# Start-up path reworked: set-up transposes reordered, and the first batch's softplus split differently between the Scalar and Vector engines

A Trainium2 kernel in raw Bass, reviewed for correctness before it was run.

## The reference

~~~python
import numpy as np
import jax
import jax.numpy as jnp
def _softmax(x, axis=-1):
    return jax.nn.softmax(x, axis=axis)
def _gelu(x):
    return jax.nn.gelu(x, approximate=True)
def _silu(x):
    return jax.nn.silu(x)
def _sigmoid(x):
    return jax.nn.sigmoid(x)
def _layernorm(x, axis=-1, eps=1e-05):
    m = jnp.mean(x, axis=axis, keepdims=True)
    v = jnp.var(x, axis=axis, keepdims=True)
    return (x - m) / jnp.sqrt(v + eps)
def _scatter_add(tgt, idx, src, axis=0):
    return tgt.at[idx].add(src)
def _segment_sum(src, seg, n):
    return jax.ops.segment_sum(src, seg, n)
kernel_name = 'mk_adaln_d1_jaxref_r8_a8bb87'
def setup_inputs(seed: int=0):
    np.random.seed(seed)
    _w = jnp.asarray
    def _L0_attn_setup():
        import jax, jax.numpy as jnp
        from jax import lax
        import numpy as np
        import math
        B, L, D_MODEL = (2, 512, 128)
        D_INNER = 2 * D_MODEL
        D_STATE = 16
        D_CONV = 4
        DT_RANK = math.ceil(D_MODEL / 16)
        def _xavier(key, shape):
            fan_out, fan_in = (shape[0], shape[1])
            a = (6.0 / (fan_in + fan_out)) ** 0.5
            return jax.random.uniform(key, shape, jnp.float32, -a, a)
        key = jax.random.key(seed)
        ks = jax.random.split(key, 8)
        conv_w = jnp.zeros((D_INNER, 1, D_CONV), jnp.float32).at[:, 0, -1].set(1.0)
        dt_init = jnp.full((D_INNER,), 0.1, jnp.float32)
        dt_b = dt_init + jnp.log(-jnp.expm1(-dt_init))
        a_init = jnp.tile(jnp.arange(1, D_STATE + 1, dtype=jnp.float32), (D_INNER, 1))
        return {'hidden_states': jax.random.normal(ks[0], (B, L, D_MODEL), jnp.float32), 'in_proj_w': _xavier(ks[1], (2 * D_INNER, D_MODEL)), 'conv_w': conv_w, 'conv_b': jnp.zeros((D_INNER,), jnp.float32), 'x_proj_w': _xavier(ks[2], (DT_RANK + 2 * D_STATE, D_INNER)), 'dt_w': _xavier(ks[3], (D_INNER, DT_RANK)), 'dt_b': dt_b, 'A_log': jnp.log(a_init), 'D': jnp.ones((D_INNER,), jnp.float32), 'out_proj_w': _xavier(ks[4], (D_MODEL, D_INNER))}
    _L0_attn_in = _L0_attn_setup()
    def _L0_ffn_setup():
        import jax, jax.numpy as jnp
        import numpy as np
        D = 128
        H = 256
        E = 8
        TOP_K = 2
        N_SHARED = 1
        B, S = (2, 128)
        key = jax.random.key(seed)
        ks = jax.random.split(key, 12)
        sc = 0.02
        return {'hidden': jax.random.normal(ks[0], (B, S, D), jnp.float32), 'router_w': jax.random.normal(ks[1], (D, E), jnp.float32) * sc, 'router_b': jnp.zeros((E,), jnp.float32), 'sw1': jax.random.normal(ks[2], (D, H), jnp.float32) * sc, 'sb1': jnp.zeros((H,), jnp.float32), 'sw2': jax.random.normal(ks[3], (H, D), jnp.float32) * sc, 'sb2': jnp.zeros((D,), jnp.float32), 'rw1': jax.random.normal(ks[4], (E, D, H), jnp.float32) * sc, 'rb1': jnp.zeros((E, H), jnp.float32), 'rw2': jax.random.normal(ks[5], (E, H, D), jnp.float32) * sc, 'rb2': jnp.zeros((E, D), jnp.float32)}
    _L0_ffn_in = _L0_ffn_setup()
    _L0_c = _w((lambda *s: np.random.randn(*s).astype(np.float32) * 0.05)(8, 128))
    _L0_wmod = _w((lambda *s: np.random.randn(*s).astype(np.float32) * 0.05)(128, 6 * 128) * 128 ** (-0.5))
    _d = {'L0_attn_hidden_states': _L0_attn_in['hidden_states'], 'L0_attn_in_proj_w': _L0_attn_in['in_proj_w'], 'L0_attn_conv_w': _L0_attn_in['conv_w'], 'L0_attn_conv_b': _L0_attn_in['conv_b'], 'L0_attn_x_proj_w': _L0_attn_in['x_proj_w'], 'L0_attn_dt_w': _L0_attn_in['dt_w'], 'L0_attn_dt_b': _L0_attn_in['dt_b'], 'L0_attn_A_log': _L0_attn_in['A_log'], 'L0_attn_D': _L0_attn_in['D'], 'L0_attn_out_proj_w': _L0_attn_in['out_proj_w'], 'L0_ffn_router_w': _L0_ffn_in['router_w'], 'L0_ffn_router_b': _L0_ffn_in['router_b'], 'L0_ffn_sw1': _L0_ffn_in['sw1'], 'L0_ffn_sb1': _L0_ffn_in['sb1'], 'L0_ffn_sw2': _L0_ffn_in['sw2'], 'L0_ffn_sb2': _L0_ffn_in['sb2'], 'L0_ffn_rw1': _L0_ffn_in['rw1'], 'L0_ffn_rb1': _L0_ffn_in['rb1'], 'L0_ffn_rw2': _L0_ffn_in['rw2'], 'L0_ffn_rb2': _L0_ffn_in['rb2'], 'L0_c': _L0_c, 'L0_wmod': _L0_wmod}
    _x0 = _d['L0_attn_hidden_states']
    _d['L0_attn_hidden_states'] = jax.random.normal(jax.random.fold_in(jax.random.key(seed), 1), (8, 512, 128), dtype=_x0.dtype)
    del _x0
    return _d
def reference(L0_attn_hidden_states, L0_attn_in_proj_w, L0_attn_conv_w, L0_attn_conv_b, L0_attn_x_proj_w, L0_attn_dt_w, L0_attn_dt_b, L0_attn_A_log, L0_attn_D, L0_attn_out_proj_w, L0_ffn_router_w, L0_ffn_router_b, L0_ffn_sw1, L0_ffn_sb1, L0_ffn_sw2, L0_ffn_sb2, L0_ffn_rw1, L0_ffn_rb1, L0_ffn_rw2, L0_ffn_rb2, L0_c, L0_wmod):
    def _L0_attn_ref(hidden_states, in_proj_w, conv_w, conv_b, x_proj_w, dt_w, dt_b, A_log, D, out_proj_w):
        import jax, jax.numpy as jnp
        from jax import lax
        import numpy as np
        import math
        B, L, D_MODEL = (2, 512, 128)
        D_INNER = 2 * D_MODEL
        D_STATE = 16
        D_CONV = 4
        DT_RANK = math.ceil(D_MODEL / 16)
        def _xavier(key, shape):
            fan_out, fan_in = (shape[0], shape[1])
            a = (6.0 / (fan_in + fan_out)) ** 0.5
            return jax.random.uniform(key, shape, jnp.float32, -a, a)
        b, l, _ = hidden_states.shape
        d_inner = conv_w.shape[0]
        n = A_log.shape[1]
        dt_rank = dt_w.shape[1]
        d_conv = conv_w.shape[-1]
        xz = hidden_states @ in_proj_w.T
        x, z = jnp.split(xz, 2, axis=-1)
        x_t = x.transpose(0, 2, 1)
        x_conv = lax.conv_general_dilated(x_t, conv_w, window_strides=(1,), padding=[(d_conv - 1, 0)], dimension_numbers=('NCH', 'OIH', 'NCH'), feature_group_count=d_inner) + conv_b[None, :, None]
        x_bld = jax.nn.silu(x_conv).transpose(0, 2, 1)
        xp = x_bld @ x_proj_w.T
        dt, Bm, Cm = jnp.split(xp, [dt_rank, dt_rank + n], axis=-1)
        delta = jax.nn.softplus(dt @ dt_w.T + dt_b)
        A = -jnp.exp(A_log)
        def step(h, inp):
            d_t, u_t, b_t, c_t = inp
            dA = jnp.exp(d_t[..., None] * A)
            h = h * dA + (d_t * u_t)[..., None] * b_t[:, None, :]
            y_t = jnp.einsum('bdn,bn->bd', h, c_t)
            return (h, y_t)
        h0 = jnp.zeros((b, d_inner, n), hidden_states.dtype)
        xs = (delta.transpose(1, 0, 2), x_bld.transpose(1, 0, 2), Bm.transpose(1, 0, 2), Cm.transpose(1, 0, 2))
        _, ys = lax.scan(step, h0, xs)
        y = ys.transpose(1, 0, 2) + x_bld * D
        y = y * jax.nn.silu(z)
        return y @ out_proj_w.T
    def _L0_ffn_ref(hidden, router_w, router_b, sw1, sb1, sw2, sb2, rw1, rb1, rw2, rb2):
        import jax, jax.numpy as jnp
        import numpy as np
        D = 128
        H = 256
        E = 8
        TOP_K = 2
        N_SHARED = 1
        B, S = (2, 128)
        b, s, d = hidden.shape
        T = b * s
        flat = hidden.reshape(T, d)
        router_logits = flat @ router_w + router_b
        router_probs = jax.nn.softmax(router_logits, axis=-1)
        topk_probs, topk_idx = jax.lax.top_k(router_probs, TOP_K)
        weights = jnp.zeros_like(router_probs).at[jnp.arange(T)[:, None], topk_idx].add(topk_probs)
        sh = jax.nn.gelu(flat @ sw1 + sb1, approximate=False)
        shared_out = (sh @ sw2 + sb2) / N_SHARED
        h1 = jax.nn.gelu(jnp.einsum('td,edh->teh', flat, rw1) + rb1[None], approximate=False)
        expert_out = jnp.einsum('teh,ehd->ted', h1, rw2) + rb2[None]
        mixed = jnp.einsum('ted,te->td', expert_out, weights)
        return (shared_out + mixed).reshape(b, s, d)
    x = L0_attn_hidden_states
    mod = (_silu(L0_c) @ L0_wmod).reshape(L0_c.shape[0], 6, 1, -1)
    sa, ca, ga, sb, cb, gb = (mod[:, 0], mod[:, 1], mod[:, 2], mod[:, 3], mod[:, 4], mod[:, 5])
    ga = (2 * (ga >= 0) - 1) * jnp.maximum(jnp.abs(ga), 0.25)
    gb = (2 * (gb >= 0) - 1) * jnp.maximum(jnp.abs(gb), 0.25)
    h = _layernorm(x, axis=-1) * (1 + ca) + sa
    x = x + ga * _L0_attn_ref(h, L0_attn_in_proj_w, L0_attn_conv_w, L0_attn_conv_b, L0_attn_x_proj_w, L0_attn_dt_w, L0_attn_dt_b, L0_attn_A_log, L0_attn_D, L0_attn_out_proj_w)
    h = _layernorm(x, axis=-1) * (1 + cb) + sb
    x = x + gb * _L0_ffn_ref(h, L0_ffn_router_w, L0_ffn_router_b, L0_ffn_sw1, L0_ffn_sb1, L0_ffn_sw2, L0_ffn_sb2, L0_ffn_rw1, L0_ffn_rb1, L0_ffn_rw2, L0_ffn_rb2)
    return x
_drawn_inputs = setup_inputs
def setup_inputs(seed=0):
    import zlib
    import numpy as np
    out = dict(_drawn_inputs(seed))
    spreads = {'L0_attn_conv_b': (0.0, 0.8),
     'L0_attn_dt_b': (-2.252168655395508, 0.6),
     'L0_attn_D': (1.0, 0.6),
     'L0_ffn_router_b': (0.0, 2.0),
     'L0_ffn_sb1': (0.0, 2.0),
     'L0_ffn_sb2': (0.0, 2.0),
     'L0_ffn_rb1': (0.0, 2.0),
     'L0_ffn_rb2': (0.0, 2.0)}
    factors = {'L0_attn_x_proj_w': 8.0,
     'L0_attn_dt_w': 8.0,
     'L0_attn_A_log': 8.0,
     'L0_ffn_router_w': 64.0,
     'L0_ffn_sw1': 48.536,
     'L0_ffn_sw2': 44.24,
     'L0_ffn_rw1': 64.0,
     'L0_ffn_rw2': 64.0}
    for name, (base, spread) in spreads.items():
        noise = np.random.default_rng([zlib.crc32(name.encode()), seed]).standard_normal(out[name].shape)
        drawn = base * np.exp(spread * noise) if base else spread * noise
        out[name] = jnp.asarray(drawn.astype(out[name].dtype))
    for name, factor in factors.items():
        out[name] = (out[name] * factor).astype(out[name].dtype)
    return out
~~~

## The kernel before

This version passed the check below.

Parts that the change does not touch are left out, as marked.

~~~python
from contextlib import ExitStack
import concourse.bass as bass
from concourse import mybir
F32 = mybir.dt.float32
F32R = mybir.dt.float32r
ALU = mybir.AluOpType
ACT = mybir.ActivationFunctionType
AX = mybir.AxisListType
B, L, DM = 8, 512, 128
DI = 2 * DM
NS = 16
R = 8
KC = 4
E, H = 8, 256
P = 128
NT = L // P
Q = DI // P
HQ = H // P
NG = 4
NC = NS // NG
CH = NC * Q
M_UP = (E + 1) * HQ
GROUPS = 2
EG = E // GROUPS
DOWNS = GROUPS * NT
UN = 2 * CH
NU = NG // 2
EPS = 1e-5
GATE_MIN = 0.25
STATE_RING = 4
DECAY_RING = 8
AHEAD = 6
BC_RING = 2
MIX_AT = {8: (0,), 9: (1,), 10: (2,), 11: (3, 4), 12: (5,), 13: (6, 7)}
ROW_RB1, ROW_SB1, ROW_CONVB, ROW_DTB, ROW_D, ROWS = 0, 16, 18, 20, 22, 24
SA, CA, GA, SB, CB, GB = range(6)
# ... lines 37 to 40 left out
def adaln_mamba_moe_kernel(nc, x, in_proj_w, conv_w, conv_b, x_proj_w, dt_w, dt_b, a_log, d_skip,
                           out_proj_w, router_w, router_b, sw1, sb1, sw2, sb2, rw1, rb1, rw2, rb2,
                           cond, wmod, out):
    bc_dram = nc.dram_tensor("bc_rows", [B, 2 * NS, L], F32).ap()
    with ExitStack() as ctx:
        def sb(name, shape, dtype=F32):
            return ctx.enter_context(nc.sbuf_tensor(name, shape, dtype))
        def sem(name):
            return ctx.enter_context(nc.semaphore(name))
# ... lines 50 to 118 left out
        psum = ctx.enter_context(nc.psum_tensor("psum", [P, 8, 512], F32))
        Y = (psum[:, 0, :], psum[:, 1, :])
        IN = psum[:, 2:4, :]
        A = (psum[:, 4, :], psum[:, 5, :])
        OUTP = psum[:, 6, :]
        G_ROWS = psum[:, 6:8, :].rearrange("p a c -> p (a c)")
        MISC = psum[:, 7, :]
        MOD = psum[:, 6, 0:6 * B]
# ... lines 127 to 204 left out
        accT_done = sem("experts_transposed")
        out_done = sem("out_done")
        silu_table = sem("silu_table_loaded")
        exp_table = sem("exp_table_loaded")
        gelu_table = sem("gelu_table_loaded")
        block = ctx.enter_context(nc.Block())
        def units_after(b, u):
            return b.i * UN + (u + 1)
        def unit(u):
            return u // (2 * Q), (u // 2) % Q, NU * (u % 2)
        CONSTS = 8
        EXPERT_LOADS = 8 * 16
        MM_COND, MM_VEC, MM_MOD, MM_TAPS, MM_PROJ = range(1, 6)
        EV_MOD, EV_TAPS, EV_PROJ = range(1, 4)
        def mixed_after(a, j):
            return mixmul_done, DOWNS * a.i + j + 1
        UP_RING = (A[0], A[1], OUTP)
        def is_last(b):
            return isinstance(b.i, int) and b.i == B - 1
        def residual_tile(b):
            return x_sb[:, :, :] if is_last(b) else x1[:, :, :]
        def pipeline(eng, slots, setup=None):
            slots(None, None, None, Batch(0, 0))
            if setup:
                setup()
            slots(None, None, Batch(0, 0), Batch(1, 1))
# ... lines 231 to 239 left out
        def _(sp):
            first = [
                (taps_in, in_raw, in_proj_w.rearrange("(j p) d -> p j d", p=P)),
                (taps_in, conv_raw, conv_w.rearrange("(q p) o k -> p q (o k)", p=P)),
# ... lines 244 to 265 left out
            def load_bc(b, pair):
                slot = pair % BC_RING
                for which, arrived in enumerate((b_in[slot], c_in[slot])):
                    if not (isinstance(b.i, int) and b.i * NC + pair < BC_RING):
                        sp.wait_ge(read_done if which else input_done,
                                   units_after(b, 2 * Q * (pair - BC_RING) + 2 * Q - 1))
                    src = bc_dram[b.i, which * NS + pair * NG:which * NS + (pair + 1) * NG, :]
# ... lines 273 to 311 left out
        def _(pool):
            pool.memset(ident[:, :], 0.0).then_inc(const_made, 1)
            pool.memset(before[:, :, :], 1.0).then_inc(const_made, 1)
            pool.memset(minus_half, -0.5).then_inc(const_made, 1)
# ... lines 316 to 325 left out
            def make_rstd(which, stats, eps_added, done, b):
                pool.wait_ge(stats, b.i + 1)
                pool.tensor_tensor(rstd[:, which, :], mean_var[:, which, :, 1], eps_tile,
                                   ALU.add).then_inc(eps_added, 1)
                pool.wait_ge(eps_added, b.i + 1)
                pool.tensor_tensor(rstd[:, which, :], rstd[:, which, :], minus_half,
                                   ALU.pow).then_inc(done, 1)
            def readout(b, u, paced=True):
                pair, q, first = unit(u)
                if u % (2 * Q) == 0:
                    pool.wait_ge(c_in[pair % BC_RING], b.i * 32 + 16 * (pair // BC_RING + 1))
# ... lines 337 to 339 left out
                pool.tensor_tensor(state[:, u % STATE_RING, :, :], state[:, u % STATE_RING, :, :],
                                   bc[:, pair % BC_RING, 1, first:first + NU, :],
                                   ALU.mult).then_inc(read_done, 1)
            def slots(b, a, n, m):
                if a:
                    readout(a, UN - 1, paced=b is not None)
                for u in range(UN - 1):
                    if b:
                        readout(b, u)
                    if a and u == 2:
                        make_rstd(1, stats2_done, rstd2_eps, rstd2_done, a)
                    if m and u == 5:
                        make_rstd(0, stats_done, rstd_eps, rstd_done, m)
            pipeline(pool, slots)
        @block.tensor
        def _(pe):
            pe.wait_ge(const_made, CONSTS)
            pe.wait_ge(cond_in, 32)
            nc.tensor.transpose(psum[:, 2, 0:B], cond_raw, ident[0:B, 0:B]).then_inc(set_mm, 1)
            pe.wait_ge(vec_in, 6 * 16)
            nc.tensor.transpose(psum[:, 3, 0:ROWS], vec_raw,
                                ident[0:ROWS, 0:ROWS]).then_inc(set_mm, 1)
            def setup():
                pe.wait_ge(cond_silu, 1)
                for j, chunk in enumerate((SA, CA, SB, CB, GA, GB)):
                    last = nc.tensor.matmul(MOD[:, j * B:(j + 1) * B],
                                            wmod_sb[:, chunk * DM:(chunk + 1) * DM], condT,
                                            start=True, stop=True)
                last.then_inc(set_mm, 1)
                pe.wait_ge(raw_ready, 1)
                for q in range(Q):
                    for k in range(KC):
                        last = nc.tensor.transpose(psum[:, 4 + q, k * P:(k + 1) * P],
                                                   conv_in_raw[:, q, k, :], ident[:, :])
                last.then_inc(set_mm, 1)
                pe.wait_ge(proj_in, 4 * 16)
                for q in range(Q):
                    cols = slice(q * P, (q + 1) * P)
                    nc.tensor.transpose(psum[:, 0, cols], in_raw[:, Q + q, :], ident[:, :])
                    nc.tensor.transpose(psum[:, 0, DI + q * P:DI + (q + 1) * P], out_raw[:, cols],
                                        ident[:, :])
                    nc.tensor.transpose(psum[0:2 * NS + R, 1, cols], dt_raw[:, q, :], ident[:, :])
                    last = nc.tensor.transpose(psum[:, 1, DI + q * 64:DI + q * 64 + 2 * NS + R],
                                               xp_raw[:, cols], ident[0:2 * NS + R, 0:2 * NS + R])
                last.then_inc(set_mm, 1)
            def y_start(b):
                if not (isinstance(b.i, int) and b.i == 0):
                    pe.wait_ge(gT_done, b.i)
                pe.wait_ge(skip_done, Q * b.i + Q)
                for q in range(Q):
                    for t in range(NT):
                        last = nc.tensor.matmul(Y[q][:, t * P:(t + 1) * P],
                                                skip[:, q, t * P:(t + 1) * P], ident[:, :],
                                                start=(t == 0), stop=False, is_transpose=True,
                                                skip_group_check=True)
                last.then_inc(skip_acc, 1)
            def y_add(b, u):
                _, q, _ = unit(u)
                pe.wait_ge(read_done, units_after(b, u))
                for s in range(NU):
                    for t in range(NT):
                        last = nc.tensor.matmul(Y[q][:, t * P:(t + 1) * P],
                                                state[:, u % STATE_RING, s, t * P:(t + 1) * P],
                                                ident[:, :], start=False,
                                                stop=(u in (UN - 3, UN - 1) and s == NU - 1),
                                                is_transpose=True, skip_group_check=True)
                last.then_inc(yacc_done, 1)
            def x_transpose(m, n, a):
                pe.wait_ge(xhat_done, m.i + 1)
                if a:
                    pe.wait_ge(w9T_done, a.i + 1)
                elif n:
                    pe.wait_ge(bcdt_done, n.i + 1)
                for t in range(NT):
                    last = nc.tensor.transpose(MISC[:, t * P:(t + 1) * P], x_sb[:, t, :], ident[:, :])
                last.then_inc(xT_done, 1)
            def conv_in(n, q):
                if q == 0:
                    if isinstance(n.i, int) and n.i == 0:
                        pe.wait_ge(set_ev, EV_TAPS)
                    pe.wait_ge(h_done, n.i + 1)
                    if not (isinstance(n.i, int) and n.i < 3):
                        pe.wait_ge(mixmul_done, DOWNS * (n.i - 2))
                    elif n.i > 0:
                        pe.wait_ge(sp_abs, Q * n.i)
                for k in range(KC):
                    last = nc.tensor.matmul(A[q], conv_in_wT[:, q, k, :], h_sb[:, k:k + L],
                                            start=(k == 0), stop=(k == KC - 1))
                last.then_inc(conv_done, 1)
            def z_proj(n, half):
                pe.wait_ge(xb_done, Q * n.i + half + 1)
                if isinstance(n.i, int) and n.i == 0:
                    pe.wait_ge(set_ev, EV_PROJ)
                for t in range(2):
                    rows_of = KC - 1 + (2 * half + t) * P
                    last = nc.tensor.matmul(A[half][:, t * DI:(t + 1) * DI],
                                            h_sb[:, rows_of:rows_of + P],
                                            z_wT[:, :], start=True, stop=True)
                last.then_inc(z_done, 1)
            def x_proj(n):
                pe.wait_ge(xb_done, Q * n.i + Q)
                for q in range(Q):
                    last = nc.tensor.matmul(MISC[0:2 * NS + R, :], xp_wT[:, q, :], du[:, n.p, q, :],
                                            start=(q == 0), stop=(q == Q - 1))
                last.then_inc(xproj_done, 1)
            def dt_proj(n):
                pe.wait_ge(bcdt_done, n.i + 1)
                for q in range(Q):
                    pe.wait_ge(zs_done, 2 * n.i + q + 1)
                    nc.tensor.matmul(A[q], dt_wT[2 * NS:2 * NS + R, q, :],
                                     bcdt[2 * NS:2 * NS + R, :], start=True,
                                     stop=True).then_inc(dt_done, 1)
            def g_transpose(a, n):
                pe.wait_ge(gT_done, a.i + 1)
                if not (isinstance(a.i, int) and a.i == 0):
                    pe.wait_ge(out_done, a.i)
                if n:
                    pe.wait_ge(bcdt_done, n.i + 1)
                else:
                    pe.wait_ge(w9T_done, a.i)
                for q in range(Q):
                    for t in range(NT):
                        last = nc.tensor.transpose(G_ROWS[:, q * L + t * P:q * L + (t + 1) * P],
                                                   gT[:, t, q * P:(q + 1) * P], ident[:, :])
                last.then_inc(g_tr, 1)
# ... lines 465 to 489 left out
            def up(a, n, m):
# ... lines 491 to 507 left out
                nc.tensor.matmul(bank, low, h2_hi[:, :], start=False,
                                 stop=True).then_inc(up_done, 1)
            def weights_transpose(a):
                pe.wait_ge(w9_done, a.i + 1)
# ... lines 512 to 516 left out
            def shared_down(a):
# ... lines 518 to 522 left out
                nc.tensor.matmul(OUTP, down_bias[:, :], w9T[:, :], start=False, stop=False,
                                 skip_group_check=True).then_inc(shared_done, 1)
            def down(a, j):
                group, t = j // NT, j % NT
# ... lines 527 to 614 left out
        def _(act):
# ... lines 616 to 625 left out
            for arrived, dst, src in loads:
                act.dma_start(dst, src).then_inc(arrived, 16)
            act.wait_ge(set_mm, MM_COND)
            nc.scalar.activation(condT, psum[:, 2, 0:B], ACT.Silu).then_inc(cond_silu, 1)
            def setup():
                act.wait_ge(vec_in, 6 * 16)
                nc.scalar.activation(a_neg[:, :, :], a_raw, ACT.Exp).then_inc(a_exp, 1)
            def load_silu_table(n):
# ... lines 634 to 637 left out
            def load_gelu_table(a):
                if not (isinstance(a.i, int) and a.i == 0):
                    act.wait_ge(gelu_table, a.i)
                nc.scalar.activation(table_scratch[:, 2:3], eps_tile[:, 0:1],
                                     ACT.Gelu).then_inc(gelu_table, 1)
            def load_exp_table(a):
                if not (isinstance(a.i, int) and a.i == 0):
                    act.wait_ge(exp_table, a.i)
                nc.scalar.activation(table_scratch[:, 1:2], eps_tile[:, 0:1],
                                     ACT.Exp).then_inc(exp_table, 1)
            def decays(b, u):
                pair, q, first = unit(u)
                r = u % DECAY_RING
                if u == 0:
                    act.wait_ge(delta_done, Q * b.i + Q)
                if not (isinstance(b.i, int) and b.i == 0 and u < DECAY_RING):
                    act.wait_ge(scan_done, units_after(b, u - DECAY_RING))
                for s in range(NU):
                    k = pair * NG + first + s
                    last = nc.scalar.activation(decay[:, r, s, 1:L], delta[:, b.p, q, 1:L], ACT.Exp,
                                                scale=a_neg[:, q, k:k + 1])
                last.then_inc(decay_done, 1)
            def h_rows(n):
                act.wait_ge(xT_done, n.i + 1)
                if not (isinstance(n.i, int) and n.i == 0):
                    act.wait_ge(z_done, 2 * n.i)
                else:
                    act.wait_ge(set_ev, EV_MOD)
                nc.scalar.activation(h_sb[:, KC - 1:KC - 1 + L], MISC, ACT.Identity,
                                     scale=modT[:, 1, bass.ds(n.i, 1)],
                                     bias=modT[:, 0, bass.ds(n.i, 1)]).then_inc(h_done, 1)
            def x_silu(n, q):
                if q == 0 and not (isinstance(n.i, int) and n.i < 2):
                    act.wait_ge(input_done, (n.i - 1) * UN)
                act.wait_ge(conv_done, Q * n.i + q + 1)
                nc.scalar.activation(du[:, n.p, q, :], A[q], ACT.Silu,
                                     bias=vec[:, ROW_CONVB + q:ROW_CONVB + q + 1]
                                     ).then_inc(xb_done, 1)
            def skip_term(n):
                act.wait_ge(delta_done, Q * n.i + Q)
                for q in range(Q):
                    act.wait_ge(xb_done, Q * n.i + q + 1)
                    nc.scalar.activation(skip[:, q, :], du[:, n.p, q, :], ACT.Identity,
                                         scale=vec[:, ROW_D + q:ROW_D + q + 1]).then_inc(skip_done, 1)
            def z_gate(n):
                if not (isinstance(n.i, int) and n.i < 2):
                    act.wait_ge(gT_done, n.i - 1)
                zs = z_silu[:, n.p, :, :].rearrange("p t c -> p (t c)")
                for j in range(2):
                    act.wait_ge(z_done, 2 * n.i + j + 1)
                    nc.scalar.activation(zs[:, j * 512:(j + 1) * 512], A[j],
                                         ACT.Silu).then_inc(zs_done, 1)
            def bcdt_rows(n):
                act.wait_ge(xproj_done, n.i + 1)
                if not (isinstance(n.i, int) and n.i == 0):
                    act.wait_ge(bc_stored, n.i * 16)
                    act.wait_ge(dt_done, Q * n.i)
                nc.scalar.activation(bcdt[:, :], MISC[0:2 * NS + R, :], ACT.Copy).then_inc(bcdt_done, 1)
            def softplus_relu(n):
                for q in range(Q):
                    act.wait_ge(dt_done, Q * n.i + q + 1)
                    nc.scalar.activation(delta[:, n.p, q, :], A[q], ACT.Relu,
                                         bias=vec[:, ROW_DTB + q:ROW_DTB + q + 1]
                                         ).then_inc(sp_relu, 1)
            def softplus_abs(n, a):
                if a:
                    act.wait_ge(oproj_done, a.i + 1)
                elif n.i > 0:
                    act.wait_ge(delta_done, Q * n.i)
                for q in range(Q):
                    act.wait_ge(dt_done, Q * n.i + q + 1)
                    nc.scalar.activation(g_soft[:, q, :], A[q], ACT.Abs,
                                         bias=vec[:, ROW_DTB + q:ROW_DTB + q + 1]
                                         ).then_inc(sp_abs, 1)
            def softplus_exp(n):
# ... lines 713 to 715 left out
            def softplus_log(n):
                act.wait_ge(sp_exp, n.i + 1)
                if not (isinstance(n.i, int) and n.i == 0):
                    act.wait_ge(skip_acc, n.i)
                nc.scalar.activation(skip[:, :, :], g_soft[:, :, :], ACT.Ln,
                                     bias=1.0).then_inc(sp_ln, 1)
            def g_rows(a, n):
                act.wait_ge(g_tr, a.i + 1)
                act.wait_ge(delta_done, Q * a.i + 2 * Q if n or isinstance(a.i, int) and a.i < B - 1
                            else Q * B)
                nc.scalar.activation(g_soft[:, :, :].rearrange("p q t -> p (q t)"), G_ROWS,
                                     ACT.Copy).then_inc(g_done, 1)
# ... lines 728 to 762 left out
            def gelu(a, m):
# ... lines 764 to 767 left out
                nc.scalar.activation(h1[:, m, :], UP_RING[m % 3], ACT.Gelu,
                                     bias=vec[:, bias:bias + 1]).then_inc(gelu_done, 1)
            def slots(b, a, n, m):
                if n:
# ... lines 772 to 788 left out
                if b:
                    decays(b, AHEAD)
                    decays(b, AHEAD + 1)
                if a:
                    router_e(a)
                if b:
                    decays(b, AHEAD + 2)
                    decays(b, AHEAD + 3)
                if a:
                    load_gelu_table(a)
# ... lines 799 to 803 left out
                if b:
                    for u in range(AHEAD + 4, AHEAD + 7):
                        decays(b, u)
                if a:
                    mix_scaled(a, 0)
                    mix_scaled(a, 1)
                if b:
                    for u in range(AHEAD + 7, UN):
                        decays(b, u)
                if a:
                    mix_scaled(a, 2)
                    mix_scaled(a, 3)
                if n:
                    skip_term(n)
                    decays(n, 0)
                if a:
                    mix_scaled(a, 4)
                if n:
                    decays(n, 1)
                if m:
                    h_rows(m)
                if a:
                    mix_scaled(a, 5)
                if n:
                    decays(n, 2)
                if a:
                    mix_scaled(a, 6)
                    mix_scaled(a, 7)
                if n:
                    decays(n, 3)
                if a:
                    acc_rows(a)
                if n:
                    for u in range(4, AHEAD):
                        decays(n, u)
            pipeline(act, slots, setup)
        @block.vector
        def _(dve):
            nc.vector.memset(h_sb[:, 0:KC - 1], 0.0)
            nc.vector.memset(decay[:, :, :, 0:1], 0.0)
            def setup():
                dve.wait_ge(set_mm, MM_VEC)
                nc.vector.tensor_copy(vec[:, :], psum[:, 3, 0:ROWS])
                dve.wait_ge(taps_in, 2 * 16)
                for q in range(Q):
                    for k in range(KC):
                        last = nc.vector.tensor_scalar(conv_in_raw[:, q, k, :], in_raw[:, q, :],
                                                       conv_raw[:, q, k:k + 1], None, ALU.mult)
                last.then_inc(raw_ready, 1)
                dve.wait_ge(set_mm, MM_MOD)
                for j in range(4):
                    last = nc.vector.tensor_scalar(modT[:, j, :], MOD[:, j * B:(j + 1) * B],
                                                   float(j % 2), None, ALU.add)
                last.then_inc(set_ev, 1)
                raw_gates = MOD[:, 4 * B:6 * B].rearrange("p (g b) -> p g b", g=2)
                nc.vector.tensor_scalar(gate_sign[:, :, :], raw_gates, 0.0, 2.0, ALU.is_ge,
                                        ALU.mult).then_inc(gate_steps, 1)
                nc.vector.tensor_scalar(gateT[:, :, :], raw_gates, -1.0, GATE_MIN, ALU.mult,
                                        ALU.max).then_inc(gate_steps, 1)
                dve.wait_ge(gate_steps, 2)
                nc.vector.tensor_tensor(gateT[:, :, :], gateT[:, :, :], raw_gates,
                                        ALU.max).then_inc(gate_steps, 1)
                dve.wait_ge(gate_steps, 3)
                nc.vector.scalar_tensor_tensor(out=gateT[:, :, :], in0=gate_sign[:, :, :],
                                               scalar=-1.0, in1=gateT[:, :, :], op0=ALU.add,
                                               op1=ALU.mult).then_inc(gate_steps, 1)
                dve.wait_ge(set_mm, MM_TAPS)
                for q in range(Q):
                    last = nc.vector.tensor_copy(
                        conv_in_wT[:, q, :, :].rearrange("p k c -> p (k c)"), psum[:, 4 + q, :])
                last.then_inc(set_ev, 1)
                dve.wait_ge(set_mm, MM_PROJ)
                nc.vector.tensor_copy(z_wT[:, :], psum[:, 0, 0:DI])
                nc.vector.tensor_copy(out_wT[:, :, :].rearrange("p q d -> p (q d)"),
                                      psum[:, 0, DI:2 * DI])
                nc.vector.tensor_copy(small_w[0:2 * NS + R, :], psum[0:2 * NS + R, 1, 0:DI])
                for q in range(Q):
                    last = nc.vector.tensor_copy(xp_wT[:, q, :],
                                                 psum[:, 1, DI + q * 64:DI + q * 64 + 2 * NS + R])
                last.then_inc(set_ev, 1)
                dve.wait_ge(a_exp, 1)
                nc.vector.tensor_scalar(a_neg[:, :, :], a_neg[:, :, :], -1.0, None, ALU.mult)
            def stats(n):
                dve.wait_ge(x_in, 16 * n.i + 16)
                for t in range(NT):
                    last = nc.vector.bn_stats(bn[:, t, :], x_sb[:, t, :])
                last.then_inc(bn_done, 1)
                dve.wait_ge(bn_done, n.i + 1)
                nc.vector.memset(pace, 0.0)
                for t in range(NT):
                    last = nc.vector.bn_aggr(mean_var[:, 0, t, :], bn[:, t, :])
                last.then_inc(stats_done, 1)
            def xhat(n):
                dve.wait_ge(rstd_done, n.i + 1)
                for t in range(NT):
                    last = nc.vector.tensor_scalar(x_sb[:, t, :], x_sb[:, t, :],
                                                   mean_var[:, 0, t, 0:1], rstd[:, 0, t:t + 1],
                                                   ALU.subtract, ALU.mult)
                last.then_inc(xhat_done, 1)
            def make_delta(n):
                e = g_soft[:, :, :]
                d = delta[:, n.p, :, :]
                dve.wait_ge(sp_relu, Q * n.i + Q)
                dve.wait_ge(sp_exp, n.i + 1)
                nc.vector.tensor_tensor(d, d, e, ALU.add).then_inc(delta_step, 1)
                dve.wait_ge(delta_step, 3 * n.i + 1)
                dve.wait_ge(sp_ln, n.i + 1)
                nc.vector.tensor_scalar(e, e, 1.0, 1.0, ALU.add,
                                        ALU.subtract).then_inc(delta_step, 1)
                dve.wait_ge(delta_step, 3 * n.i + 2)
                nc.vector.tensor_tensor(d, d, e, ALU.subtract).then_inc(delta_step, 1)
                dve.wait_ge(delta_step, 3 * n.i + 3)
                for q in range(Q):
                    nc.vector.tensor_tensor(delta[:, n.p, q, :], delta[:, n.p, q, :],
                                            skip[:, q, :], ALU.add).then_inc(delta_done, 1)
            def delta_x(n):
                dve.wait_ge(delta_done, Q * n.i + Q)
                dve.wait_ge(xproj_done, n.i + 1)
                dve.wait_ge(skip_done, Q * n.i + Q)
                nc.vector.tensor_tensor(du[:, n.p, :, :], du[:, n.p, :, :], delta[:, n.p, :, :],
                                        ALU.mult).then_inc(du_done, 1)
            def scan_input(b, u):
                pair, q, first = unit(u)
                if u == 0:
                    dve.wait_ge(du_done, b.i + 1)
                if u % (2 * Q) == 0:
                    dve.wait_ge(b_in[pair % BC_RING], b.i * 32 + 16 * (pair // BC_RING + 1))
                if not (isinstance(b.i, int) and b.i == 0 and u == 0):
                    dve.wait_ge(scan_done, units_after(b, u - 1))
                nc.vector.tensor_tensor(IN, bc[:, pair % BC_RING, 0, first:first + NU, :],
                                        du[:, b.p, q:q + 1, :].broadcast_to([P, NU, L]),
                                        ALU.mult).then_inc(input_done, 1)
            def scan(b, u):
                dve.wait_ge(decay_done, units_after(b, u))
                if not (isinstance(b.i, int) and b.i == 0 and u < STATE_RING):
                    dve.wait_ge(yacc_done, units_after(b, u - STATE_RING))
                dve.wait_ge(input_done, units_after(b, u))
                nc.vector.tensor_tensor_scan(
                    state[:, u % STATE_RING, :, :].rearrange("p n t -> p (n t)"),
                    decay[:, u % DECAY_RING, :, :].rearrange("p n t -> p (n t)"),
                    IN.rearrange("p n t -> p (n t)"), 0.0, ALU.mult, ALU.add).then_inc(scan_done, 1)
            def gate_y(a):
                dve.wait_ge(yacc_done, units_after(a, UN - 1))
                dve.wait_ge(zs_done, 2 * a.i + 2)
                if not (isinstance(a.i, int) and a.i == 0):
                    dve.wait_ge(mixT_done, DOWNS * a.i)
                nc.vector.tensor_tensor(
                    gT.rearrange("p t (q c) -> p q t c", q=Q),
                    psum[:, 0:2, :].rearrange("p q (t c) -> p q t c", t=NT),
                    z_silu[:, a.p, :, :].rearrange("p t (q c) -> p q t c", q=Q),
                    ALU.mult).then_inc(gT_done, 1)
            def residual(a):
# ... lines 956 to 958 left out
                nc.vector.tensor_tensor(x1_tile, OUTP.rearrange("p (t d) -> p t d", t=NT), x1_tile,
                                        ALU.add).then_inc(x1_done, 1)
                dve.wait_ge(x1_done, a.i + 1)
                for t in range(NT):
# ... lines 963 to 979 left out
            def logits(a):
# ... lines 981 to 984 left out
                nc.vector.tensor_tensor(lg[:, :, :], MISC[:, 0:NT * E].rearrange("p (t e) -> p t e", t=NT),
                                        router_bias[:, :].unsqueeze(1).broadcast_to([P, NT, E]),
                                        ALU.add).then_inc(lg_step, 1)
                dve.wait_ge(lg_step, 3 * a.i + 1)
                nc.vector.tensor_reduce(rmax, lg[:, :, :], AX.X, ALU.max).then_inc(lg_step, 1)
                dve.wait_ge(lg_step, 3 * a.i + 2)
                nc.vector.tensor_tensor(lg[:, :, :], lg[:, :, :],
                                        rmax.unsqueeze(2).broadcast_to([P, NT, E]),
                                        ALU.subtract).then_inc(lg_step, 1)
            def top2(a):
                k = 8 * a.i
                dve.wait_ge(router_exp, a.i + 1)
                nc.vector.tensor_reduce(rsum, ex[:, :, :], AX.X, ALU.add).then_inc(prob_step, 1)
                dve.wait_ge(prob_step, k + 1)
                nc.vector.reciprocal(rmax, rsum).then_inc(prob_step, 1)
# ... lines 1000 to 1016 left out
                nc.vector.tensor_tensor(gt_eq[:, 0, :, :, :], gt_eq[:, 0, :, :, :],
                                        gt_eq[:, 1, :, :, :], ALU.add).then_inc(prob_step, 1)
                dve.wait_ge(prob_step, k + 7)
                nc.vector.tensor_reduce(rank[:, :, :], gt_eq[:, 0, :, :, :], AX.X,
                                        ALU.add).then_inc(prob_step, 1)
                dve.wait_ge(prob_step, k + 8)
                nc.vector.scalar_tensor_tensor(out=w9[:, :, 0:E], in0=rank[:, :, :], scalar=1.5,
                                               in1=pr[:, :, :], op0=ALU.is_lt,
                                               op1=ALU.mult).then_inc(w9_done, 1)
            def split_up_weights():
                dve.wait_ge(experts_in, EXPERT_LOADS)
                nc.vector.tensor_copy(up_hi[:, :, :], up_raw).then_inc(up_high, 1)
                dve.wait_ge(up_high, 1)
                nc.vector.tensor_tensor(up_lo[:, :, :], up_raw, up_hi[:, :, :].bitcast(F32),
                                        ALU.subtract).then_inc(up_split, 1)
            def split_h2(a):
                dve.wait_ge(h2_high, a.i + 1)
                if not (isinstance(a.i, int) and a.i == 0):
                    dve.wait_ge(up_done, M_UP * a.i)
                nc.vector.tensor_tensor(h2_lo[:, :], h2[:, :], h2_hi[:, :].bitcast(F32),
                                        ALU.subtract).then_inc(h2_split, 1)
            def finish(a):
                dve.wait_ge(accT_done, a.i + 1)
                nc.vector.tensor_tensor(out_sb[:, :, :], OUTP.rearrange("p (t d) -> p t d", t=NT),
                                        residual_tile(a), ALU.add).then_inc(out_done, 1)
            def slots(b, a, n, m):
                if b:
# ... lines 1044 to 1067 left out
                    scan_input(b, 5)
                    scan(b, 5)
                if a:
                    top2(a)
                if b:
                    scan_input(b, 6)
                if m:
                    stats(m)
                if b:
                    scan(b, 6)
                if m:
                    xhat(m)
                if b:
                    scan_input(b, 7)
                    scan(b, 7)
                if n:
                    make_delta(n)
                    if isinstance(n.i, int) and n.i == 0:
                        split_up_weights()
                for u in range(8, UN):
                    if b:
                        scan_input(b, u)
                    if a:
                        if u == UN - 1:
                            finish(a)
                    if b:
                        scan(b, u)
                    if n and u == 12:
                        delta_x(n)
            pipeline(dve, slots, setup)
_INS = ["L0_attn_hidden_states", "L0_attn_in_proj_w", "L0_attn_conv_w", "L0_attn_conv_b",
# ... lines 1099 to 1102 left out
_OUTS = [((B, L, DM), "float32")]
def kernel(**inputs):
# ... lines 1105 to 1110 left out
    for name in _INS:
        a = _np.ascontiguousarray(inputs[name])
        arrays[f"in_{name}_dram"] = a
        args.append(nc.dram_tensor(f"in_{name}_dram", a.shape, _mybir.dt.from_np(a.dtype),
                                   kind="ExternalInput").ap())
    for i, (shape, dtype) in enumerate(_OUTS):
        dt = _mybir.dt.from_np(_np.dtype(dtype))
        args.append(nc.dram_tensor(f"out_{i}_dram", shape, dt, kind="ExternalOutput").ap())
    adaln_mamba_moe_kernel(nc, *args)
    r = _run(nc, [arrays], core_ids=[0])
    return r.results[0]["out_0_dram"]
~~~

## The change

The change shortens the latency before the first scan. The modulation matmuls run as soon as the conditioning vector is ready, and the transposed bias rows move to the end of set-up behind a new event, `EV_VEC`. For batch 0 the relu half of softplus moves from the Scalar engine to the otherwise idle Vector engine. Its rounding correction goes into `gT_mix`, so it need not wait for the logarithm, and the expert-weight split fills the Vector engine's earlier idle time.

~~~diff
--- before.py
+++ after.py
@@ -213,10 +213,10 @@
         def unit(u):
             return u // (2 * Q), (u // 2) % Q, NU * (u % 2)
         CONSTS = 8
         EXPERT_LOADS = 8 * 16
-        MM_COND, MM_VEC, MM_MOD, MM_TAPS, MM_PROJ = range(1, 6)
-        EV_MOD, EV_TAPS, EV_PROJ = range(1, 4)
+        MM_COND, MM_MOD, MM_TAPS, MM_PROJ, MM_VEC = range(1, 6)
+        EV_MOD, EV_TAPS, EV_PROJ, EV_VEC = range(1, 5)
         def mixed_after(a, j):
             return mixmul_done, DOWNS * a.i + j + 1
         UP_RING = (A[0], A[1], OUTP)
         def is_last(b):
@@ -355,18 +355,15 @@
         def _(pe):
             pe.wait_ge(const_made, CONSTS)
             pe.wait_ge(cond_in, 32)
             nc.tensor.transpose(psum[:, 2, 0:B], cond_raw, ident[0:B, 0:B]).then_inc(set_mm, 1)
-            pe.wait_ge(vec_in, 6 * 16)
-            nc.tensor.transpose(psum[:, 3, 0:ROWS], vec_raw,
-                                ident[0:ROWS, 0:ROWS]).then_inc(set_mm, 1)
+            pe.wait_ge(cond_silu, 1)
+            for j, chunk in enumerate((SA, CA, SB, CB, GA, GB)):
+                last = nc.tensor.matmul(MOD[:, j * B:(j + 1) * B],
+                                        wmod_sb[:, chunk * DM:(chunk + 1) * DM], condT,
+                                        start=True, stop=True)
+            last.then_inc(set_mm, 1)
             def setup():
-                pe.wait_ge(cond_silu, 1)
-                for j, chunk in enumerate((SA, CA, SB, CB, GA, GB)):
-                    last = nc.tensor.matmul(MOD[:, j * B:(j + 1) * B],
-                                            wmod_sb[:, chunk * DM:(chunk + 1) * DM], condT,
-                                            start=True, stop=True)
-                last.then_inc(set_mm, 1)
                 pe.wait_ge(raw_ready, 1)
                 for q in range(Q):
                     for k in range(KC):
                         last = nc.tensor.transpose(psum[:, 4 + q, k * P:(k + 1) * P],
@@ -381,8 +378,11 @@
                     nc.tensor.transpose(psum[0:2 * NS + R, 1, cols], dt_raw[:, q, :], ident[:, :])
                     last = nc.tensor.transpose(psum[:, 1, DI + q * 64:DI + q * 64 + 2 * NS + R],
                                                xp_raw[:, cols], ident[0:2 * NS + R, 0:2 * NS + R])
                 last.then_inc(set_mm, 1)
+                pe.wait_ge(vec_in, 6 * 16)
+                nc.tensor.transpose(psum[:, 3, 0:ROWS], vec_raw,
+                                    ident[0:ROWS, 0:ROWS]).then_inc(set_mm, 1)
             def y_start(b):
                 if not (isinstance(b.i, int) and b.i == 0):
                     pe.wait_ge(gT_done, b.i)
                 pe.wait_ge(skip_done, Q * b.i + Q)
@@ -421,8 +421,9 @@
                     if not (isinstance(n.i, int) and n.i < 3):
                         pe.wait_ge(mixmul_done, DOWNS * (n.i - 2))
                     elif n.i > 0:
                         pe.wait_ge(sp_abs, Q * n.i)
+                        pe.wait_ge(sp_relu, Q * n.i)
                 for k in range(KC):
                     last = nc.tensor.matmul(A[q], conv_in_wT[:, q, k, :], h_sb[:, k:k + L],
                                             start=(k == 0), stop=(k == KC - 1))
                 last.then_inc(conv_done, 1)
@@ -668,8 +669,10 @@
                                      bias=modT[:, 0, bass.ds(n.i, 1)]).then_inc(h_done, 1)
             def x_silu(n, q):
                 if q == 0 and not (isinstance(n.i, int) and n.i < 2):
                     act.wait_ge(input_done, (n.i - 1) * UN)
+                if q == 0 and isinstance(n.i, int) and n.i == 0:
+                    act.wait_ge(set_ev, EV_VEC)
                 act.wait_ge(conv_done, Q * n.i + q + 1)
                 nc.scalar.activation(du[:, n.p, q, :], A[q], ACT.Silu,
                                      bias=vec[:, ROW_CONVB + q:ROW_CONVB + q + 1]
                                      ).then_inc(xb_done, 1)
@@ -693,8 +696,10 @@
                     act.wait_ge(bc_stored, n.i * 16)
                     act.wait_ge(dt_done, Q * n.i)
                 nc.scalar.activation(bcdt[:, :], MISC[0:2 * NS + R, :], ACT.Copy).then_inc(bcdt_done, 1)
             def softplus_relu(n):
+                if isinstance(n.i, int) and n.i == 0:
+                    return
                 for q in range(Q):
                     act.wait_ge(dt_done, Q * n.i + q + 1)
                     nc.scalar.activation(delta[:, n.p, q, :], A[q], ACT.Relu,
                                          bias=vec[:, ROW_DTB + q:ROW_DTB + q + 1]
@@ -812,9 +817,12 @@
                         decays(b, u)
                 if a:
                     mix_scaled(a, 2)
                     mix_scaled(a, 3)
-                if n:
+                if n and isinstance(n.i, int) and n.i == 0:
+                    decays(n, 0)
+                    skip_term(n)
+                elif n:
                     skip_term(n)
                     decays(n, 0)
                 if a:
                     mix_scaled(a, 4)
@@ -841,10 +849,8 @@
         def _(dve):
             nc.vector.memset(h_sb[:, 0:KC - 1], 0.0)
             nc.vector.memset(decay[:, :, :, 0:1], 0.0)
             def setup():
-                dve.wait_ge(set_mm, MM_VEC)
-                nc.vector.tensor_copy(vec[:, :], psum[:, 3, 0:ROWS])
                 dve.wait_ge(taps_in, 2 * 16)
                 for q in range(Q):
                     for k in range(KC):
                         last = nc.vector.tensor_scalar(conv_in_raw[:, q, k, :], in_raw[:, q, :],
@@ -880,8 +886,10 @@
                 for q in range(Q):
                     last = nc.vector.tensor_copy(xp_wT[:, q, :],
                                                  psum[:, 1, DI + q * 64:DI + q * 64 + 2 * NS + R])
                 last.then_inc(set_ev, 1)
+                dve.wait_ge(set_mm, MM_VEC)
+                nc.vector.tensor_copy(vec[:, :], psum[:, 3, 0:ROWS]).then_inc(set_ev, 1)
                 dve.wait_ge(a_exp, 1)
                 nc.vector.tensor_scalar(a_neg[:, :, :], a_neg[:, :, :], -1.0, None, ALU.mult)
             def stats(n):
                 dve.wait_ge(x_in, 16 * n.i + 16)
@@ -900,20 +908,31 @@
                                                    mean_var[:, 0, t, 0:1], rstd[:, 0, t:t + 1],
                                                    ALU.subtract, ALU.mult)
                 last.then_inc(xhat_done, 1)
             def make_delta(n):
+                first = isinstance(n.i, int) and n.i == 0
                 e = g_soft[:, :, :]
+                kept = gT_mix[:, :].rearrange("p (q t) -> p q t", q=Q) if first else e
                 d = delta[:, n.p, :, :]
+                if first:
+                    for q in range(Q):
+                        dve.wait_ge(dt_done, q + 1)
+                        nc.vector.tensor_scalar(delta[:, n.p, q, :], A[q],
+                                                vec[:, ROW_DTB + q:ROW_DTB + q + 1], 0.0, ALU.add,
+                                                ALU.max).then_inc(sp_relu, 1)
                 dve.wait_ge(sp_relu, Q * n.i + Q)
                 dve.wait_ge(sp_exp, n.i + 1)
                 nc.vector.tensor_tensor(d, d, e, ALU.add).then_inc(delta_step, 1)
                 dve.wait_ge(delta_step, 3 * n.i + 1)
-                dve.wait_ge(sp_ln, n.i + 1)
-                nc.vector.tensor_scalar(e, e, 1.0, 1.0, ALU.add,
+                if not first:
+                    dve.wait_ge(sp_ln, n.i + 1)
+                nc.vector.tensor_scalar(kept, e, 1.0, 1.0, ALU.add,
                                         ALU.subtract).then_inc(delta_step, 1)
                 dve.wait_ge(delta_step, 3 * n.i + 2)
-                nc.vector.tensor_tensor(d, d, e, ALU.subtract).then_inc(delta_step, 1)
+                nc.vector.tensor_tensor(d, d, kept, ALU.subtract).then_inc(delta_step, 1)
                 dve.wait_ge(delta_step, 3 * n.i + 3)
+                if first:
+                    dve.wait_ge(sp_ln, 1)
                 for q in range(Q):
                     nc.vector.tensor_tensor(delta[:, n.p, q, :], delta[:, n.p, q, :],
                                             skip[:, q, :], ALU.add).then_inc(delta_done, 1)
             def delta_x(n):
@@ -1076,15 +1095,15 @@
                 if b:
                     scan(b, 6)
                 if m:
                     xhat(m)
+                if n and isinstance(n.i, int) and n.i == 0:
+                    split_up_weights()
                 if b:
                     scan_input(b, 7)
                     scan(b, 7)
                 if n:
                     make_delta(n)
-                    if isinstance(n.i, int) and n.i == 0:
-                        split_up_weights()
                 for u in range(8, UN):
                     if b:
                         scan_input(b, u)
                     if a:
~~~

## The check

The check is the build for the chip, then a run in the instruction-level simulator with its race detector on. The run must end, and the outputs must be finite and agree with the reference within bounds. The ways it can end:

A. it passes
B. a data race: two accesses to the same memory (SBUF, PSUM or DRAM) that nothing orders, a PSUM bank conflict among them
C. a semaphore race: a wait that different increments can meet, or an increment or clear that is not ordered with a wait and can change what the wait sees
D. deadlock or hang: instructions wait on each other for ever, whether the build finds the cycle, the simulator stops, or the run times out
E. NaN or inf turns up in an output or on the way
F. wrong values: finite, but they differ from the reference by more than the check allows
G. a read of memory that was never written or still holds another tile's data, or an access out of bounds
H. the build refuses the kernel: no space, an operand or instruction that the hardware rules do not allow, or a check of the builder such as low-precision accumulation
I. the chip stops the program with an error

## The review, before the run

**PSUM banks 4 and 5 in batch 0 (least trusted).** `dt_proj(0)` writes `A[q]` and raises `dt_done` to q+1.
- Before, both readers (`softplus_relu`, `softplus_abs`) were Scalar instructions and ran in sequence.
- Now `make_delta(0)` waits `dve.wait_ge(dt_done, q + 1)` and the Vector engine reads `A[q]`. `softplus_abs(0)` waits for the same `dt_done` value and the Scalar engine reads the same 128 partitions of that bank.
- For n=0 with `a` None, `softplus_abs` has no other wait. The Vector engine reaches `sp_exp` only after its two reads, and no Scalar instruction waits for `sp_relu`.
- The two reads are therefore unordered, on bank 4 and again on bank 5, and one event releases both.
- The bytes are only read, so a plain read/write race rule would accept this. The Trainium skill's PSUM page counts a ScalarE read against a VectorE read of one bank and quadrant as a collision, with wrong data for the readers.
- A wait on `sp_abs` before the Vector reads would close it. None is present.

**Reuse of A by batch 1.** `conv_in(1)` now waits for `sp_abs` ≥ 2 and `sp_relu` ≥ 2, so the Vector reads finish before the overwrite. Safe.

**`sp_relu` with two producers.** The Vector engine supplies 1 and 2. The Scalar engine supplies 3 and 4 only after `dt_done` ≥ 3. That lies behind `conv_in(1)`, which waited for `sp_relu` ≥ 2. The increments are totally ordered.

**Set-up counts.**
- `set_mm`: cond 1, mod 2, taps 3, proj 4, vec 5, matching the new `range(1, 6)` names.
- `set_ev`: mod 1, taps 2, proj 3, vec 4. Each semaphore has one producer engine, in program order.

**Inputs of the modulation matmuls.** `cond_in` ≥ 32 means two loads. `vec_in` has six, which the five row groups and A_log account for, so `wmod_sb` belongs to `cond_in`. Dropping the earlier `vec_in` wait looks safe, though the load list is not shown.

**Set-up banks.** Cond uses 2, vec 3, mod 6, the first x transpose 7, taps 4–5, proj 0–1. Vec is read from bank 3 before any `scan_input` writes `IN`.

**`vec` readers.** The first Scalar use is `x_silu(0, 0)`, which waits for `EV_VEC`. The new Vector use follows `dt_done`, which depends on that `x_silu` through `xb_done`, x_proj and `bcdt_done`.

**`gT_mix` as scratch.** `gate_y` waits for the previous batch's `mixT_done`, so gT and mix share 1024 columns, which fits [P, 2, 512]. Its first regular writer is `gate_y(0)`, later on the same engine. `delta_step` values 2 and 3 order the write, the read and reuse.

**`g_soft` and `skip`.** The correction no longer overwrites `g_soft`, so Ln can read it concurrently. `softplus_abs(1)` waits for `delta_done` ≥ 2. The add of `skip` still waits for `sp_ln` ≥ 1. `skip_term(0)` still waits for `delta_done` before overwriting `skip`, and `delta_x` waits for `skip_done`.

**`split_up_weights` earlier.** The `experts_in` wait is unchanged. The Vector engine has already waited for `MM_VEC` and `a_exp`, so all set-up reads are finished.

**Deadlock.** `x_silu(0)` needs `EV_VEC`, which needs the end of PE set-up. That needs `raw_ready` and DMAs, none of which depends on `x_silu`. `MM_MOD` needs only `cond_silu`. No cycle was found.

**Numerics.** relu(x + b) + e − ((e + 1) − 1) + ln(1 + e) is unchanged algebraically and in fp32. A pointer scalar followed by an immediate is an ordinary `tensor_scalar`.

The remaining doubt is whether the detector counts an unordered read/read pair on one PSUM bank.

A 0.41, B 0.48, C 0.02, D 0.02, E 0.01, F 0.02, G 0.01, H 0.02, I 0.01

Forecast: B

## The result

The version failed with a data race.

~~~text
PsumBankConflict: PSUM bank conflict (core 0): Activation READ(psum) and the earlier DVE READ(psum) both use PSUM bank 4, partitions 0-31, and nothing orders them: the earlier instruction is DVE instruction #56 and engine Activation is only synchronized with DVE instructions through #39. Two engines may not access one 2048-byte PSUM bank within the same 32-partition quadrant at the same time, reads included and whether or not their bytes overlap (here partitions 0-127 on DVE and 0-127 on Activation): the bank is one single-ported RAM per partition and the hardware does not arbitrate. On trn2 the NEFF runs to completion and NRT reports TRAINIUM_NC_ERROR_TYPE_PSUM_COLLISION (NRT_EXEC_COMPLETED_WITH_ERR, code 1004), a colliding read can return corrupted data and a colliding Activation or DVE write is mostly dropped; measured for every pairing of a PE write, an Activation read or write and a DVE read or write in one block, clean across quadrants and across banks. Order the two with a semaphore wait, or put them on different banks. (neuron-cc's scheduler fences such pairs, in a pass concourse does not run; Tile serializes the accesses to each PSUM bank.)
Prior Instruction I-5037 : DVE TensorScalarPtr wait:S[dt_done]>=1 out=[dt.float32@delta_set:[[2048, 128], [1, 512]]] in=[dt.float32@psum_set+2048:[[4096, 128], [1, 512]], dt.float32@vec_set+20:[[24, 128], [1, 1]], 0] op0=AluOpType.add reverse0=False op1=AluOpType.max reverse1=False apply_transpose=False is_tensor_scalar_addr=False is_scalar_tensor_tensor=False is_tensor_tensor_scan=False negate_second_output=False  update:S[softplus_relu]++1
Current Instruction I-3574 : ACT Activation wait:S[dt_done]>=1 out=[dt.float32@g_soft_set:[[1024, 128], [1, 512]]] in=[dt.float32@psum_set+2048:[[4096, 128], [1, 512]], dt.float32@vec_set+20:[[24, 128], [1, 1]], 1, 0] func=ActivationFunctionType.Abs  update:S[softplus_abs]++1
~~~

## The repair

A later version passed the same check. Against the failing version:

~~~diff
--- before.py
+++ after.py
@@ -909,19 +909,19 @@
                                                    ALU.subtract, ALU.mult)
                 last.then_inc(xhat_done, 1)
             def make_delta(n):
                 first = isinstance(n.i, int) and n.i == 0
                 e = g_soft[:, :, :]
                 kept = gT_mix[:, :].rearrange("p (q t) -> p q t", q=Q) if first else e
                 d = delta[:, n.p, :, :]
                 if first:
                     for q in range(Q):
-                        dve.wait_ge(dt_done, q + 1)
+                        dve.wait_ge(sp_abs, q + 1)
                         nc.vector.tensor_scalar(delta[:, n.p, q, :], A[q],
                                                 vec[:, ROW_DTB + q:ROW_DTB + q + 1], 0.0, ALU.add,
                                                 ALU.max).then_inc(sp_relu, 1)
                 dve.wait_ge(sp_relu, Q * n.i + Q)
                 dve.wait_ge(sp_exp, n.i + 1)
                 nc.vector.tensor_tensor(d, d, e, ALU.add).then_inc(delta_step, 1)
                 dve.wait_ge(delta_step, 3 * n.i + 1)
                 if not first:
                     dve.wait_ge(sp_ln, n.i + 1)
~~~

## Why

The fault lies in moving one of two readers of `A[q]` to another engine without ordering it against the other.

In the version before, `softplus_relu` and `softplus_abs` were both Scalar instructions, so program order separated their reads of `A[0]` and `A[1]`. The change makes `softplus_relu` return for batch 0, and `make_delta` does that work on the Vector engine. It waits with `dve.wait_ge(dt_done, q + 1)` and then reads `A[q]`. `softplus_abs(0)` has `a` as None and `n.i` equal to 0, so its only wait is `act.wait_ge(dt_done, Q * n.i + q + 1)`, the same value. One increment from `dt_proj` releases both engines onto one bank, and neither waits for the other.

The tool's operands match. `psum_set+2048` is 4 × 512 elements, which is bank 4 and `A[0]`. `vec_set+20` is `ROW_DTB + 0`, so both instructions are the q = 0 ones. Both wait on `dt_done` ≥ 1. One increments `softplus_relu`, the other `softplus_abs`.

The instruction numbers can be counted as well, starting at 1 and not counting waits.
- The two memsets are 1–2. `stats` for batch 0 (four bn_stats, a memset, four bn_aggr) is 3–11, and its `xhat` is 12–15.
- Set-up has 25 instructions, 16–40. The copy into `vec` that raises `EV_VEC` is 39.
- In the next slot, `stats` for batch 1 is 41–49, its `xhat` 50–53, and `split_up_weights` 54–55. The first relu of `make_delta` is therefore 56.

This agrees with the message: Scalar was synchronized through #39, by `act.wait_ge(set_ev, EV_VEC)` in `x_silu`, while the read in question is #56. The count assumes that left-out lines in `slots` add no Vector instruction here. The match with #56 supports that.

The q = 1 pair has the same gap on bank 5. The report names only the first conflict.

The PE writes on either side of these reads are ordered. PE writes the banks in `dt_proj` before `dt_done` rises, and `conv_in(1)` waits for both `sp_abs` and `sp_relu` before it writes again. The new `sp_relu` wait orders PE against the Vector reads, but it cannot order Scalar against Vector.

The repair changes one line: the Vector engine waits for `sp_abs` ≥ q + 1 instead of `dt_done` ≥ q + 1. In the printed code only the Scalar engine increments `sp_abs`, once per q, on the Abs instruction that reads the bank. The Vector read of bank 4 therefore starts after the Scalar read of it has completed, and likewise for bank 5. The old condition is still implied, since each Abs waited for `dt_done`. `softplus_abs(0)` needs nothing from `make_delta`, so no cycle is added. This is a cure: a true order now exists. Its price is that the relu on the Vector engine starts only after the Abs of the same q.

The other edits were kept unchanged in the version that passed, so they are not the cause: the new order of the set-up transposes, `EV_VEC`, `gT_mix` as scratch, the earlier `split_up_weights`, and the swap of `skip_term` and the first decay.

The evidence does not settle whether the two reads would overlap in time. The message establishes only that nothing orders them.

## On a chip

It can do harm on a chip. The Trainium skill's PSUM page reports that a ScalarE read and a VectorE read overlapping on one bank and quadrant raise a collision error with status 1004 after the run completes, and that colliding readers mostly get wrong data. Whether these two reads overlap depends on timing that no run above shows.

## The review in hindsight

The review was right and named the cause. The deciding step was to list the waits of both readers of `A[q]`, find that "one event releases both", and then apply the rule that two reads from different engines also collide. It also named the wait that the repair added.

One point was weaker than it needed to be. It closed with "The remaining doubt is whether the detector counts an unordered read/read pair on one PSUM bank" and left 0.41 on a pass. The PSUM page it relied on includes reads against reads explicitly, and the check's own list puts a PSUM bank conflict under data races. With the missing order already shown in code, B deserved a clearer lead.

## What to carry to other kernels

When an instruction moves from one engine to another, list every other access to the PSUM bank it touches, reads included, because the program order that separated it from the accesses left on its old engine is gone. Two consumers on different engines that wait for the same value of the producer's semaphore are ordered after the producer, but that wait does not order them against each other. If both use one bank and quadrant, let one wait for the other's completion semaphore, or put them on different banks. A new wait that protects the next writer does not order the two readers.
